# Attention setup: weight loads and weight splitting spread over the sync, scalar, GpSimd and vector engines, and the first loads of the residual stream moved into the setup block

A Trainium2 kernel in raw Bass, reviewed for correctness before it was run.

## The reference

~~~python
import numpy as np
import jax
import jax.numpy as jnp
def _softmax(x, axis=-1):
    return jax.nn.softmax(x, axis=axis)
def _gelu(x):
    return jax.nn.gelu(x, approximate=True)
def _silu(x):
    return jax.nn.silu(x)
def _sigmoid(x):
    return jax.nn.sigmoid(x)
def _layernorm(x, axis=-1, eps=1e-05):
    m = jnp.mean(x, axis=axis, keepdims=True)
    v = jnp.var(x, axis=axis, keepdims=True)
    return (x - m) / jnp.sqrt(v + eps)
def _scatter_add(tgt, idx, src, axis=0):
    return tgt.at[idx].add(src)
def _segment_sum(src, seg, n):
    return jax.ops.segment_sum(src, seg, n)
kernel_name = 'mk_audio_tower_d1_tok_aud1d1024_r4_793f22'
def setup_inputs(seed: int=0):
    np.random.seed(seed)
    _w = jnp.asarray
    def _rec_inputs():
        import jax
        import jax.numpy as jnp
        _rk = jax.random.key(seed)
        x = -9.80646e-05 + 1.00041 * jax.random.normal(jax.random.fold_in(_rk, 1), (16, 4000), jnp.float32)
        return x
    x = _rec_inputs()
    def _L0_tok_setup():
        import jax, jax.numpy as jnp
        import numpy as np
        P = 16
        key = jax.random.key(seed)
        ks = jax.random.split(key, 7)
        B, L = (128, 1024)
        I, H = (512, 256)
        F = 2 * P
        s_in = 1.0 / np.sqrt(F)
        s_mid = 1.0 / np.sqrt(I)
        return {'x': jax.random.normal(ks[0], (B, L), jnp.float32), 'W_h': jax.random.normal(ks[1], (I, F), jnp.float32) * s_in, 'b_h': jax.random.normal(ks[2], (I,), jnp.float32) * s_in, 'W_o': jax.random.normal(ks[3], (H, I), jnp.float32) * s_mid, 'b_o': jax.random.normal(ks[4], (H,), jnp.float32) * s_mid, 'W_r': jax.random.normal(ks[5], (H, F), jnp.float32) * s_in, 'b_r': jax.random.normal(ks[6], (H,), jnp.float32) * s_in}
    _L0_tok_all = _L0_tok_setup()
    _L0_tok_in = {k: v for k, v in _L0_tok_all.items() if k in ('W_h', 'b_h', 'W_o', 'b_o', 'W_r', 'b_r')}
    del _L0_tok_all
    def _L0_attn_setup():
        import math
        import jax, jax.numpy as jnp
        import numpy as np
        D_MODEL = 256
        N_HEADS = 16
        D_K = D_MODEL // N_HEADS
        D_C = 64
        B, S = (2, 512)
        key = jax.random.key(seed)
        ks = jax.random.split(key, 7)
        sd = lambda fan_in: 1.0 / math.sqrt(fan_in)
        return {'x': jax.random.normal(ks[0], (B, S, D_MODEL), dtype=jnp.float32), 'W_dq': jax.random.uniform(ks[1], (D_MODEL, D_C), minval=-sd(D_MODEL), maxval=sd(D_MODEL), dtype=jnp.float32), 'W_uq': jax.random.uniform(ks[2], (D_C, N_HEADS * D_K), minval=-sd(D_C), maxval=sd(D_C), dtype=jnp.float32), 'W_dkv': jax.random.uniform(ks[3], (D_MODEL, D_C), minval=-sd(D_MODEL), maxval=sd(D_MODEL), dtype=jnp.float32), 'W_uk': jax.random.uniform(ks[4], (D_C, N_HEADS * D_K), minval=-sd(D_C), maxval=sd(D_C), dtype=jnp.float32), 'W_uv': jax.random.uniform(ks[5], (D_C, N_HEADS * D_K), minval=-sd(D_C), maxval=sd(D_C), dtype=jnp.float32), 'W_o': jax.random.uniform(ks[6], (N_HEADS * D_K, D_MODEL), minval=-sd(N_HEADS * D_K), maxval=sd(N_HEADS * D_K), dtype=jnp.float32)}
    _L0_attn_all = _L0_attn_setup()
    _L0_attn_in = {k: v for k, v in _L0_attn_all.items() if k in ('W_dq', 'W_uq', 'W_dkv', 'W_uk', 'W_uv', 'W_o')}
    del _L0_attn_all
    def _L0_ffn_setup():
        import jax, jax.numpy as jnp
        import numpy as np
        TOPK = 2
        key = jax.random.key(seed)
        ks = jax.random.split(key, 7)
        B, S, D, E = (4, 1024, 256, 8)
        F = 4 * D
        s = 0.02
        return {'x': jax.random.normal(ks[0], (B, S, D), dtype=jnp.float32), 'router_w': jax.random.normal(ks[1], (D, E), dtype=jnp.float32) * s, 'router_b': jax.random.normal(ks[2], (E,), dtype=jnp.float32) * s, 'w1': jax.random.normal(ks[3], (E, D, F), dtype=jnp.float32) * s, 'b1': jax.random.normal(ks[4], (E, F), dtype=jnp.float32) * s, 'w2': jax.random.normal(ks[5], (E, F, D), dtype=jnp.float32) * s, 'b2': jax.random.normal(ks[6], (E, D), dtype=jnp.float32) * s}
    _L0_ffn_all = _L0_ffn_setup()
    _L0_ffn_in = {k: v for k, v in _L0_ffn_all.items() if k in ('router_w', 'router_b', 'w1', 'b1', 'w2', 'b2')}
    del _L0_ffn_all
    return {'x': x, 'L0_tok_W_h': _L0_tok_in['W_h'], 'L0_tok_b_h': _L0_tok_in['b_h'], 'L0_tok_W_o': _L0_tok_in['W_o'], 'L0_tok_b_o': _L0_tok_in['b_o'], 'L0_tok_W_r': _L0_tok_in['W_r'], 'L0_tok_b_r': _L0_tok_in['b_r'], 'L0_attn_W_dq': _L0_attn_in['W_dq'], 'L0_attn_W_uq': _L0_attn_in['W_uq'], 'L0_attn_W_dkv': _L0_attn_in['W_dkv'], 'L0_attn_W_uk': _L0_attn_in['W_uk'], 'L0_attn_W_uv': _L0_attn_in['W_uv'], 'L0_attn_W_o': _L0_attn_in['W_o'], 'L0_ffn_router_w': _L0_ffn_in['router_w'], 'L0_ffn_router_b': _L0_ffn_in['router_b'], 'L0_ffn_w1': _L0_ffn_in['w1'], 'L0_ffn_b1': _L0_ffn_in['b1'], 'L0_ffn_w2': _L0_ffn_in['w2'], 'L0_ffn_b2': _L0_ffn_in['b2']}
def reference(x, L0_tok_W_h, L0_tok_b_h, L0_tok_W_o, L0_tok_b_o, L0_tok_W_r, L0_tok_b_r, L0_attn_W_dq, L0_attn_W_uq, L0_attn_W_dkv, L0_attn_W_uk, L0_attn_W_uv, L0_attn_W_o, L0_ffn_router_w, L0_ffn_router_b, L0_ffn_w1, L0_ffn_b1, L0_ffn_w2, L0_ffn_b2):
    import jax
    import jax.numpy as jnp
    def _L0_tok_ref(x, W_h, b_h, W_o, b_o, W_r, b_r):
        import jax, jax.numpy as jnp
        import numpy as np
        P = 16
        B, L = x.shape
        pad = -L % P
        mask = jnp.ones_like(x)
        if pad > 0:
            x = jnp.pad(x, ((0, 0), (pad, 0)))
            mask = jnp.pad(mask, ((0, 0), (pad, 0)))
        xp = x.reshape(B, -1, P)
        mp = mask.reshape(B, -1, P)
        x_cat = jnp.concatenate([xp, mp], axis=-1)
        hid = jax.nn.silu(jnp.einsum('bnf,if->bni', x_cat, W_h) + b_h)
        out = jnp.einsum('bni,hi->bnh', hid, W_o) + b_o
        res = jnp.einsum('bnf,hf->bnh', x_cat, W_r) + b_r
        return out + res
    def _L0_attn_ref(x, W_dq, W_uq, W_dkv, W_uk, W_uv, W_o):
        import math
        import jax, jax.numpy as jnp
        import numpy as np
        D_MODEL = 256
        N_HEADS = 16
        D_K = D_MODEL // N_HEADS
        D_C = 64
        B, S = (2, 512)
        Bx, Sx, _ = x.shape
        c_q = x @ W_dq
        Q = (c_q @ W_uq).reshape(Bx, Sx, N_HEADS, D_K)
        c_kv = x @ W_dkv
        K = (c_kv @ W_uk).reshape(Bx, Sx, N_HEADS, D_K)
        V = (c_kv @ W_uv).reshape(Bx, Sx, N_HEADS, D_K)
        scores = jnp.einsum('bqhd,bkhd->bhqk', Q, K) / math.sqrt(D_K)
        causal = jnp.tril(jnp.ones((Sx, Sx), dtype=bool))
        scores = jnp.where(causal, scores, -jnp.inf)
        attn = jax.nn.softmax(scores, axis=-1)
        out = jnp.einsum('bhqk,bkhd->bqhd', attn, V).reshape(Bx, Sx, N_HEADS * D_K)
        return out @ W_o
    def _L0_ffn_ref(x, router_w, router_b, w1, b1, w2, b2):
        import jax, jax.numpy as jnp
        import numpy as np
        TOPK = 2
        E = w1.shape[0]
        logits = jnp.einsum('bsd,de->bse', x, router_w) + router_b
        probs = jax.nn.softmax(logits, axis=-1)
        topv, topi = jax.lax.top_k(probs, TOPK)
        gates = jnp.sum(jax.nn.one_hot(topi, E, dtype=x.dtype) * topv[..., None], axis=-2)
        out = jnp.zeros_like(x)
        for e in range(E):
            h = jax.nn.gelu(jnp.einsum('bsd,df->bsf', x, w1[e]) + b1[e], approximate=False)
            y = jnp.einsum('bsf,fd->bsd', h, w2[e]) + b2[e]
            out = out + gates[..., e:e + 1] * y
        return out
    h = _L0_tok_ref(x, L0_tok_W_h, L0_tok_b_h, L0_tok_W_o, L0_tok_b_o, L0_tok_W_r, L0_tok_b_r)
    h = h + _L0_attn_ref(_layernorm(h, axis=-1), L0_attn_W_dq, L0_attn_W_uq, L0_attn_W_dkv, L0_attn_W_uk, L0_attn_W_uv, L0_attn_W_o)
    h = h + _L0_ffn_ref(_layernorm(h, axis=-1), L0_ffn_router_w, L0_ffn_router_b, L0_ffn_w1, L0_ffn_b1, L0_ffn_w2, L0_ffn_b2)
    return h
_drawn_inputs = setup_inputs
def setup_inputs(seed=0):
    import zlib
    import numpy as np
    out = dict(_drawn_inputs(seed))
    spreads = {}
    factors = {'L0_attn_W_dq': 8.0,
     'L0_attn_W_uq': 8.0,
     'L0_attn_W_uk': 8.0,
     'L0_ffn_router_w': 2.71,
     'L0_ffn_router_b': 8.0,
     'L0_ffn_w1': 2.696,
     'L0_ffn_b1': 23.314,
     'L0_ffn_b2': 8.0}
    for name, (base, spread) in spreads.items():
        noise = np.random.default_rng([zlib.crc32(name.encode()), seed]).standard_normal(out[name].shape)
        drawn = base * np.exp(spread * noise) if base else spread * noise
        out[name] = jnp.asarray(drawn.astype(out[name].dtype))
    for name, factor in factors.items():
        out[name] = (out[name] * factor).astype(out[name].dtype)
    return out
~~~

## The kernel before

This version passed the check below.

Parts that the change does not touch are left out, as marked.

~~~python
from contextlib import ExitStack
import concourse.bass as bass
from concourse import mybir
F32 = mybir.dt.float32
F32R = mybir.dt.float32r
BF16 = mybir.dt.bfloat16
I32 = mybir.dt.int32
U32 = mybir.dt.uint32
ALU = mybir.AluOpType
ACT = mybir.ActivationFunctionType
AX = mybir.AxisListType
B, L = 16, 4000
PATCH = 16
S = L // PATCH
TT = S // 2
NT = B * S // TT
NTOK = B * S
D = 256
DC = D // 128
I = 512
IC = I // 128
H, DK = 16, 16
LOW = 64
NG = H // 4
E, F, TOPK = 8, 1024, 2
FC = F // 128
EPS = 1e-5
NEG = -1e30
SCALE = float(DK) ** -0.5
XT_TERMS = 6 * PATCH
KX = XT_TERMS + 3
ROWS = 256
RP = ROWS // 128
REGION = 4256
NTILE = (NTOK * TOPK + E * (ROWS - 1)) // ROWS
PW = 272
W16 = NTILE + 2
def build(nc, x, W_h, b_h, tW_o, b_o, W_r, b_r, W_dq, W_uq, W_dkv, W_uk, W_uv, aW_o,
          router_w, router_b, w1, b1, w2, b2, out):
    with ExitStack() as ctx:
        def sem(name):
            return ctx.enter_context(nc.semaphore(name))
        def sb(name, shape, dt, c=ctx):
            return c.enter_context(nc.sbuf_tensor(name, shape, dt))
        acc = nc.dram_tensor("acc", (NTOK + ROWS, D), F32, kind="Internal").ap()
        rows = nc.dram_tensor("rows", (E * REGION + ROWS, PW), F32, kind="Internal").ap()
        ps = ctx.enter_context(nc.psum_tensor("ps", [128, 8, 512], F32))
        w1s = sb("w1s", [128, E, DC, 2, F], BF16)
        w2s = sb("w2s", [128, E, FC, 2, D], BF16)
        b1s = sb("b1s", [128, E, FC], F32)
# ... lines 51 to 58 left out
def tokenizer(env, ctx):
    nc, ps, ident, identb = env["nc"], env["ps"], env["ident"], env["identb"]
    x, W_h, b_h, tW_o, b_o, W_r, b_r = (env[k] for k in ("x", "W_h", "b_h", "tW_o", "b_o", "W_r", "b_r"))
    acc, w1, w2, b1, w1s, w2s, b1s = (env[k] for k in ("acc", "w1", "w2", "b1", "w1s", "w2s", "b1s"))
    sem = env["sem"]
    NJ = IC + DC
    with ExitStack() as own:
        def sb(name, shape, dt):
            return own.enter_context(nc.sbuf_tensor(name, shape, dt))
# ... lines 68 to 73 left out
        bin_ = sb("bin", [128, NJ], F32)
        bout = sb("bout", [128, DC], F32)
        bsum = sb("bsum", [128, NJ], F32)
        bres = sb("bres", [128, NJ], F32)
        won = sb("won", [128, DC, I], F32)
        xt = sb("xt", [KX, NT * TT], BF16)
        wt = sb("wt", [KX, NJ * 128], BF16)
# ... lines 81 to 92 left out
        def load_w(sp, e, u):
            src = (w1 if u == 0 else w2)[bass.ds(e, 1), :, :]
            sp.dma_start(wraw[u][:, :].rearrange("p (c n) -> p c n", c=DC if u == 0 else FC),
                         src.rearrange("o (c p) n -> p (o c) n", p=128)).then_inc(w_loaded[u], 16)
        def split3(dve, src, rest, dst, terms):
            for k in range(3):
                first = terms[k][0]
                dve.tensor_copy(dst(first), src if k == 0 else rest)
                dve.drain()
                for t in terms[k][1:]:
                    dve.tensor_copy(dst(t), dst(first))
                if k < 2:
                    dve.tensor_tensor(rest, src if k == 0 else rest, dst(first), ALU.subtract)
                dve.drain()
        with nc.Block() as block:
            @block.sync
            def _(sp):
# ... lines 110 to 119 left out
                sp.wait_ge(consts, 1)
                sp.dma_start(acc[NTOK:NTOK + ROWS, :].rearrange("(t p) d -> p t d", p=128), zrow[:, :, :]).then_inc(zero_out, 16)
                sp.wait_ge(zero_out, 16)
            @block.scalar
# ... lines 124 to 191 left out
        with nc.Block() as block:
            @block.sync
            def _(sp):
                def pair(e, last):
                    for u in range(2):
# ... lines 197 to 200 left out
                        sp.wait_ge(h_ready, 2 * e + u + 1)
                        sp.dma_start(acc[bass.ds((2 * e + u) * S, S), :].rearrange("(t p) d -> p t d", p=TT),
                                     hout[u][:, :, :]).then_inc(h_stored[u], 16)
                with sp.Fori(0, E - 1) as e:
# ... lines 205 to 209 left out
            def _(act):
                def pair(e, first):
                    for u in range(2):
# ... lines 213 to 217 left out
                        act.wait_ge(w_loaded[u], (e + 1) * 16)
                        ws, c = (w1s, DC) if u == 0 else (w2s, FC)
                        act.copy(ws[:, bass.ds(e, 1), :, 0, :].rearrange("p o c n -> p (o c) n"),
                                 wraw[u][:, :].rearrange("p (c n) -> p c n", c=c)).then_inc(w_high, 1)
                pair(0, True)
# ... lines 223 to 225 left out
            def _(dve):
                def pair(e, first):
                    for u in range(2):
                        dve.wait_ge(w_high, 2 * e + u + 1)
                        ws, c = (w1s, DC) if u == 0 else (w2s, FC)
                        dve.tensor_tensor(ws[:, bass.ds(e, 1), :, 1, :].rearrange("p o c n -> p (o c) n"),
                                          wraw[u][:, :].rearrange("p (c n) -> p c n", c=c),
                                          ws[:, bass.ds(e, 1), :, 0, :].rearrange("p o c n -> p (o c) n"),
                                          ALU.subtract).then_inc(w_low, 1)
                        dve.wait_ge(h_ps, 2 * e + u + 1)
                        if not first:
# ... lines 237 to 243 left out
            def _(pe):
                def hidden(s, u):
                    for c in range(IC):
                        mm = pe.matmul(ps[:, 2 * u + c // 2, (c % 2) * S:(c % 2 + 1) * S],
                                       wt[:, c * 128:(c + 1) * 128], xt[:, bass.ds(s * S, S)], start=True, stop=True)
                    mm.then_inc(hid_ps, 1)
                def output(s, u, first):
                    if not first:
                        pe.wait_ge(h_ready, s - 1)
                    for t in range(2):
                        o = ps[0:TT, 4 + u, t * D:(t + 1) * D]
                        pe.matmul(o, xt[:, bass.ds(s * S + t * TT, TT)], wt[:, IC * 128:NJ * 128],
                                  start=True, stop=False)
                        if t == 0:
# ... lines 258 to 273 left out
def attention(env):
    nc, ps, ident, identb, sem = env["nc"], env["ps"], env["ident"], env["identb"], env["sem"]
    W_dq, W_uq, W_dkv, W_uk, W_uv, aW_o = (env[k] for k in ("W_dq", "W_uq", "W_dkv", "W_uk", "W_uv", "aW_o"))
    router_w, router_b, acc, rows = (env[k] for k in ("router_w", "router_b", "acc", "rows"))
    count, region0 = env["count"], env["region0"]
    HALF = TT + 1
    BS = HALF + S
    MAXROW = 3 * DK
    BQ, BK, BSC, BST, BO_, BM = 0, 1, 2, 4, 6, 7
    BR = BS + 2 * E
    LAST = B - 1
    with ExitStack() as own:
        def sb(name, shape, dt):
            return own.enter_context(nc.sbuf_tensor(name, shape, dt))
        wd = sb("wd", [128, DC, 2, 2, LOW], F32)
        wuh = [sb(f"wuh{k}", [128, H // 2, 2, 4, DK], F32R) for k in range(2)]
        wul = [sb(f"wul{k}", [128, H // 2, 2, 4, DK], F32R) for k in range(2)]
        wvh, wvl = sb("wvh", [128, D], F32R), sb("wvl", [128, D], F32R)
        wo = sb("wo", [128, DC, D], F32)
        rw = sb("rw", [128, DC, E], F32)
        rb = sb("rb", [TT, 1, E], F32)
        ccol = sb("ccol", [128, 4], F32)
        s_q, s_k, s_c, k_one = (ccol[:, j:j + 1] for j in range(4))
# ... lines 297 to 302 left out
        tok_i = sb("tok_i", [TT, 2], I32)
        token = sb("token", [TT, 2], F32)
        reg_i = sb("reg_i", [128, E], I32)
        minus_half = sb("minus_half", [TT, 2], F32)
        h_ln = sb("h_ln", [TT, 2, D], F32)
        h_new = sb("h_new", [TT, 2, D], F32)
        st6 = sb("st6", [TT, 2, 2, 6], F32)
        mv = sb("mv", [TT, 2, 2, 2], F32)
        var_e = sb("var_e", [TT, 2, 2], F32)
        rstd = sb("rstd", [TT, 2, 2], F32)
        less_mean = sb("less_mean", [TT, 2, 2], F32)
        shift = sb("shift", [TT, 2, 2], F32)
        xn = sb("xn", [TT, 2, D], F32)
        xnt = sb("xnt", [128, DC, S], F32)
        cs = sb("cs", [128, 2, S], F32R)
        q_r, k_r = sb("q_r", [128, 2, S], F32R), sb("k_r", [128, 2, S], F32R)
        c_r = q_r
        qs = sb("qs", [128, NG, 2, S], F32R)
        ks = sb("ks", [128, NG, 2, S], F32R)
        v = sb("v", [TT, 2, H, DK + 1], F32)
        mx = sb("mx", [TT, 2, 4], F32)
        mxt = sb("mxt", [TT, 2, 2, 2, LOW], F32)
        p_all = sb("p", [128, 2, 4, BS], F32)
        p = p_all[0:TT]
        setup_part = p_all[:, :, :, :].rearrange("p a h n -> p (a h n)")
        wu = setup_part[:, 0:3 * D].rearrange("p (k n) -> p k n", n=D)
        crow = setup_part[0:1, 3 * D:3 * D + 512].rearrange("p (k n) -> p k n", n=128)
        os_ = sb("os", [128, NG, S], F32)
        rden = sb("rden", [TT, 2, H], F32)
        on = xn
        ont = xnt
        x2t = sb("x2t", [128, DC, S], F32)
        pay = sb("pay", [TT, 2, PW], F32)
        lg = sb("lg", [TT, 2, E], F32)
        lgx = sb("lgx", [TT, 2, E], F32)
        ex = sb("ex", [TT, 2, E], F32)
        small = sb("small", [TT, 4, 2], F32)
        top = sb("top", [TT, 2, 8], F32)
        topi = sb("topi", [TT, 2, 8], U32)
        topf = sb("topf", [TT, 2, 2], F32)
        hot = sb("hot", [TT, 2, 2, E], F32)
        hotb = sb("hotb", [TT, 2, E], BF16)
        rank = sb("rank", [TT, 2, E], F32)
        slotf = sb("slotf", [TT, 2, 2], F32)
        slot = sb("slot", [TT, 2, 2], I32)
        bw_in, rb_in, ccol_in = sem("bw_in"), sem("rb_in"), sem("ccol_in")
        zeroed, consts_ready, crow_ready, weights_split = (
            sem("zeroed"), sem("consts_ready"), sem("crow_ready"), sem("weights_split"))
        with nc.Block() as block:
            @block.sync
            def _(sp):
                for c in range(DC):
                    for k, w in enumerate((W_dq, W_dkv)):
                        for r in range(2):
                            sp.dma_start(wd[:, c, k, r, :], w[c * 128:(c + 1) * 128, :]).then_inc(bw_in, 16)
                for k, w in enumerate((W_uq, W_uk, W_uv)):
                    for r in range(2):
                        sp.dma_start(wu[r * LOW:(r + 1) * LOW, k, :], w).then_inc(bw_in, 16)
                sp.dma_start(wo[:, :, :], aW_o.rearrange("(c p) n -> p c n", p=128)).then_inc(bw_in, 16)
                sp.dma_start(rw[:, :, :], router_w.rearrange("(c p) n -> p c n", p=128)).then_inc(bw_in, 16)
                sp.dma_start(rb[:, 0, :], router_b.rearrange("(o e) -> o e", o=1).broadcast_to([TT, E])).then_inc(rb_in, 16)
                sp.wait_ge(crow_ready, 1)
                with nc.allow_non_contiguous_dma(reason="512 factors, once"):
                    for j in range(4):
                        sp.dma_start(ccol[:, j:j + 1], crow[0:1, j, :]).then_inc(ccol_in, 16)
                sp.wait_ge(ccol_in, 64)
            @block.gpsimd
            def _(pool):
                for m in (mask_q, mask_k, ones):
                    pool.memset(m[:, :] if m is ones else m[:, :, :], 1.0 if m is ones else 0.0)
                pool.memset(below[:, :], 1.0)
                pool.memset(mxt[:, :, :, :, :], 0.0)
                pool.memset(v[:, :, :, :], 0.0)
                pool.memset(minus_half[:, :], -0.5)
                pool.memset(pay[:, :, :], 0.0)
                pool.iota(iota_i[:, :], pattern=[[1, E]], base=0, channel_multiplier=0)
                pool.iota(tok_i[:, :], pattern=[[TT, 2]], base=0, channel_multiplier=1)
                pool.iota(reg_i[:, :], pattern=[[REGION, E]], base=0, channel_multiplier=0)
                pool.drain()
                pool.affine_select(out=mask_q[:, :, :], in_=mask_q[:, :, :], compare_op=ALU.is_ge, fill=NEG, base=0,
                                   pattern=[[1, 2], [-1, HALF]], channel_multiplier=1)
                pool.affine_select(out=mask_k[:, :, :], in_=mask_k[:, :, :], compare_op=ALU.is_ge, fill=NEG, base=0,
                                   pattern=[[-1, 2], [1, HALF]], channel_multiplier=-1)
                pool.affine_select(out=below[:, :], in_=below[:, :], compare_op=ALU.is_gt, fill=0.0, base=0,
                                   pattern=[[1, TT]], channel_multiplier=-1)
                pool.memset(v[:, :, :, DK:DK + 1], 1.0)
                pool.tensor_copy(iota_e[:, 0, :], iota_i[:, :])
                pool.tensor_copy(token[:, :], tok_i[:, :])
                pool.tensor_copy(region0[:, :], reg_i[:, :])
                pool.tensor_copy(count[:, :], reg_i[:, :])
                pool.drain()
            @block.vector
            def _(dve):
                dve.memset(ps[:, BO_, 0:S], 0.0)
                dve.memset(crow[:, :, :], 0.0)
                for w in (*wuh, *wul):
                    dve.memset(w[:, :, :, :, :].bitcast(F32), 0.0)
                dve.memset(wvl[:, :].bitcast(F32), 0.0)
                dve.drain()
                for a in range(2):
                    o = a * LOW
                    dve.memset(crow[:, 0, o + DK:o + 2 * DK], -1.0)
                    dve.memset(crow[:, 1, o + 2 * DK:o + 3 * DK], -1.0)
                    dve.memset(crow[:, 1, o + MAXROW:o + MAXROW + 2], 1.0)
                    dve.memset(crow[:, 3, o + MAXROW:o + MAXROW + 2], 1.0)
                dve.memset(crow[:, 2, LOW:128], -1.0)
                dve.drain()
                dve.nop().then_inc(crow_ready, 1)
                dve.wait_ge(bw_in, 16 * (4 * DC + 8))
                for k in range(2):
                    src = wu[:, k, :].rearrange("p (h a d) -> p h a d", a=2, d=DK)
                    for r in range(3):
                        dve.tensor_copy(wuh[k][:, :, :, r, :], src)
                    dve.drain()
                    for r in range(3):
                        dve.tensor_tensor(wul[k][0:LOW, :, :, r, :], src[0:LOW], wuh[k][0:LOW, :, :, 0, :],
                                          ALU.subtract)
                dve.tensor_copy(wvh[:, :], wu[:, 2, :])
                dve.drain()
                dve.tensor_tensor(wvl[0:LOW, :], wu[0:LOW, 2, :], wvh[0:LOW, :], ALU.subtract)
                dve.drain()
                dve.wait_ge(rb_in, 16)
        q_ps, k_ps, q_round, k_round, q_split, k_split = (
            sem("q_ps"), sem("k_ps"), sem("q_round"), sem("k_round"), sem("q_split"), sem("k_split"))
        s_ps, max_read, max_rows, max_ps, q_aug = (
            sem("s_ps"), sem("max_read"), sem("max_rows"), sem("max_ps"), sem("q_aug"))
        st_ps, exp_done, pv_ps, o_read = sem("st_ps"), sem("exp_done"), sem("pv_ps"), sem("o_read")
        v_ps, v_ready, c_ps, c_round, c_split = sem("v_ps"), sem("v_ready"), sem("c_ps"), sem("c_round"), sem("c_split")
        turn_o_ps, o_normed, turn_n_ps, on_turned, ao_ps, h_done = (
            sem("turn_o_ps"), sem("o_normed"), sem("turn_n_ps"), sem("on_turned"), sem("ao_ps"), sem("h_done"))
        h_kept = sem("h_kept")
        ln1_var, ln1_ready, xn_ready, xt_ps, xn_turned = (
            sem("ln1_var"), sem("ln1_ready"), sem("xn_ready"), sem("xn_ps"), sem("xn_turned"))
        ln2_var, ln2_ready, x2_ready, x2_ps, x2_turned = (
            sem("ln2_var"), sem("ln2_ready"), sem("x2_ready"), sem("x2_ps"), sem("x2_turned"))
        lg_ps, lg_ready, lg_exp, hot_ready, rank_ps, slots_ready = (
            sem("lg_ps"), sem("lg_ready"), sem("lg_exp"), sem("hot_ready"), sem("rank_ps"), sem("slots_ready"))
        rank_read = sem("rank_read")
        ln_loaded, res_loaded, scattered = sem("ln_loaded"), sem("res_loaded"), sem("scattered")
        def seq_rows(b):
            return acc[bass.ds(b * S, S), :].rearrange("(t p) d -> p t d", p=TT)
        with nc.Block() as block:
            @block.sync
            def _(sp):
                def load_ln(b):
                    sp.dma_start(h_ln[:, :, :], seq_rows(b)).then_inc(ln_loaded, 16)
                def load_res(b, first):
                    if not first:
                        sp.wait_ge(h_kept, 16 * b)
                        sp.wait_ge(x2_ready, b)
                    sp.dma_start(h_new[:, :, :], seq_rows(b)).then_inc(res_loaded, 16)
                def keep(b):
                    sp.wait_ge(h_done, b + 1)
                    sp.dma_start(seq_rows(b), h_new[:, :, :]).then_inc(h_kept, 16)
                load_ln(0)
                load_res(0, True)
                sp.wait_ge(xn_ready, 1)
                load_ln(1)
                sp.wait_ge(xn_ready, 2)
                load_ln(2)
                def ahead(b):
                    sp.wait_ge(xn_ready, b + 2)
                    load_ln(b + 2)
                ahead(1)
                keep(0)
                with sp.Fori(2, LAST) as b:
                    ahead(b)
                    load_res(b - 1, False)
                    keep(b - 1)
                for b in (LAST - 1, LAST):
                    load_res(b, False)
                    keep(b)
                sp.wait_ge(h_kept, 16 * B)
            @block.scalar
            def _(act):
                def exps(n, g, q):
                    act.wait_ge(st_ps, 2 * n + q + 1)
                    act.activation(p[:, g % 2, 2 * q:2 * q + 2, :], ps[0:TT, BST:BST + 2, 0:BS],
                                   ACT.Exp, scale=SCALE).then_inc(exp_done, 1)
                def round_qk(m, g):
                    act.wait_ge(q_ps, m + 1)
                    act.activation(q_r[:, :, :].rearrange("p a n -> p (a n)"), ps[:, BQ, 0:2 * S],
                                   ACT.Copy).then_inc(q_round, 1)
                    act.wait_ge(k_ps, m + 1)
                    act.activation(k_r[:, :, :].rearrange("p a n -> p (a n)"), ps[:, BK, 0:2 * S],
                                   ACT.Identity, bias=k_one).then_inc(k_round, 1)
                def round_c(b):
                    act.wait_ge(c_ps, b + 1)
                    act.activation(c_r[:, :, :].rearrange("p a n -> p (a n)"), ps[:, BM, 0:2 * S],
                                   ACT.Copy).then_inc(c_round, 1)
                def copy_v(b, first):
                    act.wait_ge(v_ps, b + 1)
                    if not first:
                        act.wait_ge(pv_ps, NG * b)
                    act.copy(v[:, :, :, 0:DK], ps[0:TT, BM, :].rearrange("p (t h d) -> p t h d", t=2, d=DK)
                             ).then_inc(v_ready, 1)
                def copy_o(n, g):
                    act.wait_ge(pv_ps, n + 1)
                    act.copy(os_[:, g, :], ps[:, BO_, 0:S]).then_inc(o_read, 1)
                def copy_turned(ready, b, dst, done):
                    act.wait_ge(ready, b + 1)
                    act.copy(dst[:, :, :].rearrange("p c n -> p (c n)"), ps[:, BM, 0:2 * S]).then_inc(done, 1)
                def exp_logits(b):
                    act.wait_ge(lg_ready, b + 1)
                    act.activation(ex[:, :, :], lgx[:, :, :], ACT.Exp).then_inc(lg_exp, 1)
                def normalise(h, k, dst, done):
                    for t in range(2):
                        ins = act.activation(dst[:, t, 0:D], h[:, t, :], ACT.Identity, bias=shift[:, k, t:t + 1],
                                             scale=rstd[:, k, t:t + 1])
                    ins.then_inc(done, 1)
                def ln1(b, turned=None, n=0):
                    act.wait_ge(ln1_ready, b + 1)
                    if turned is not None:
                        act.wait_ge(turned, n)
                    normalise(h_ln, 0, xn, xn_ready)
                def ln2(b, first=False):
                    act.wait_ge(ln2_ready, b + 1)
                    if not first:
                        act.wait_ge(scattered, 64 * b)
                    normalise(h_new, 1, pay, x2_ready)
                ln1(0)
                copy_turned(xt_ps, 0, xnt, xn_turned)
# ... lines 525 to 583 left out
            def _(pool):
# ... lines 585 to 589 left out
                def scatter(placed):
                    pool.wait_ge(ln1_var, 1)
                    pool.wait_ge(slots_ready, placed)
                    for t in range(2):
                        for k in range(2):
                            pool.indirect_dma_start(
                                out=rows[:, :], out_offset=bass.IndirectOffsetOnAxis(ap=slot[:, t, k:k + 1], axis=0),
                                in_=pay[:, t, :], in_offset=None).then_inc(scattered, 16)
                for b in range(4):
                    factors(b, 0, ln1_var, ln1_ready)
# ... lines 600 to 607 left out
                scatter(B)
                pool.wait_ge(scattered, 64 * B)
            @block.vector
            def _(dve):
                def split(out, r, factor, src, done):
                    dve.scalar_tensor_tensor(out=out, in0=r, scalar=factor, in1=src,
                                             op0=ALU.mult, op1=ALU.add).then_inc(done, 1)
                def split_qk(m, g):
# ... lines 616 to 632 left out
                def rows_of_max(m):
# ... lines 634 to 637 left out
                    dve.scalar_tensor_tensor(out=mxt[:, :, :, :, MAXROW + 1], in0=m4, scalar=-1.0,
                                             in1=mxt[:, :, :, :, MAXROW], op0=ALU.mult,
                                             op1=ALU.subtract).then_inc(max_rows, 1)
                def augment(n, g):
                    dve.wait_ge(max_ps, n + 1)
                    o = qs[:, g, :, :].rearrange("p a n -> p (a n)")
                    dve.tensor_tensor(o, ps[:, BQ, 0:2 * S], o, ALU.add).then_inc(q_aug, 1)
                def norm_o(b, t):
                    dve.wait_ge(turn_o_ps, 2 * b + t + 1)
                    o = ps[0:TT, BM, :].rearrange("p (h c) -> p h c", c=32)
                    dve.reciprocal(rden[:, t, :], o[:, :, DK])
                    dve.drain()
                    dve.tensor_tensor(on[:, t, :].rearrange("p (h c) -> p h c", c=DK), o[:, :, 0:DK],
                                      rden[:, t, :].unsqueeze(2).broadcast_to([TT, H, DK]),
                                      ALU.mult).then_inc(o_normed, 1)
                def stats(h, k, done):
# ... lines 654 to 661 left out
                def ln1_stats(b):
                    dve.wait_ge(ln_loaded, 16 * b + 16)
                    stats(h_ln, 0, ln1_var)
                def add_res(b, first):
                    dve.wait_ge(ao_ps, b + 1)
                    dve.wait_ge(res_loaded, 16 * b + 16)
                    if not first:
                        dve.wait_ge(h_kept, 16 * b)
                    dve.tensor_tensor(h_new[:, :, :].rearrange("p t d -> p (t d)"), ps[0:TT, BM, :],
                                      h_new[:, :, :].rearrange("p t d -> p (t d)"), ALU.add).then_inc(h_done, 1)
                def ln2_stats():
                    dve.drain()
                    stats(h_new, 1, ln2_var)
                def logits(b):
                    dve.wait_ge(lg_ps, b + 1)
                    dve.tensor_tensor(lg[:, :, :], ps[0:TT, BSC, BS:BS + 2 * E].rearrange("p (t e) -> p t e", e=E),
                                      rb[:, :, :].broadcast_to([TT, 2, E]), ALU.add)
                    dve.drain()
                    for t in range(2):
                        dve.max(top[:, t, :], lg[:, t, :])
                    dve.drain()
                    dve.tensor_tensor(lgx[:, :, :], lg[:, :, :], top[:, :, 0:1].broadcast_to([TT, 2, E]),
                                      ALU.subtract).then_inc(lg_ready, 1)
                def choose(b):
                    for t in range(2):
# ... lines 687 to 690 left out
                    for k in range(2):
                        dve.tensor_tensor(hot[:, k, :, :], iota_e[:, :, :].broadcast_to([TT, 2, E]),
                                          topf[:, :, k:k + 1].broadcast_to([TT, 2, E]), ALU.is_equal)
                    dve.drain()
                    dve.tensor_tensor(hotb[:, :, :], hot[:, 0, :, :], hot[:, 1, :, :], ALU.add).then_inc(hot_ready, 1)
                def gates(b):
# ... lines 697 to 701 left out
                    dve.tensor_tensor(ex[:, :, :], ex[:, :, :],
                                      small[:, 1, :].unsqueeze(2).broadcast_to([TT, 2, E]), ALU.mult)
                    dve.drain()
                    dve.tensor_tensor(pay[:, :, D:D + E], ex[:, :, :], hotb[:, :, :], ALU.mult)
# ... lines 706 to 708 left out
                def take_ranks(b):
                    dve.wait_ge(rank_ps, b + 1)
                    dve.tensor_tensor(rank[:, :, :],
                                      ps[0:TT, BSC, BR:BR + 2 * E].rearrange("p (t e) -> p t e", e=E),
                                      count[0:TT, :].unsqueeze(1).broadcast_to([TT, 2, E]), ALU.add)
                    dve.drain()
                    dve.tensor_tensor(count[:, :], count[:, :], ps[:, BSC, BR + 2 * E:BR + 3 * E],
# ... lines 716 to 724 left out
                for b in range(2):
                    if b:
                        dve.wait_ge(xn_ready, b)
                    ln1_stats(b)
                    if b == 0:
# ... lines 730 to 801 left out
            def _(pe):
                def project(m, g):
                    for k, bank, done in ((0, BQ, q_ps), (1, BK, k_ps)):
                        for r in range(2):
                            o = ps[:, bank, r * S:(r + 1) * S]
                            w = 2 * g + r
                            pe.matmul(o, wuh[k][:, w, :, :, :].rearrange("p a r d -> p (a r d)"), cs[:, k, :],
                                      start=True, stop=False)
                            mm = pe.matmul(o, wul[k][:, w, :, :, :].rearrange("p a r d -> p (a r d)"), cs[:, k, :],
                                           start=False, stop=True)
                        mm.then_inc(done, 1)
                def masked(bank, mask, parts):
# ... lines 814 to 816 left out
                    for lhs, rhs, o in parts:
                        mm = pe.matmul(o, lhs, rhs, start=False, stop=True, skip_group_check=True)
                    return mm
                def scores(m, g, q):
                    for a in range(2):
                        rr = slice(a * LOW, (a + 1) * LOW)
                        mm = masked(BSC + a, mask_q, [
                            (qs[rr, g, q, 0:TT], ks[rr, g, q, 0:HALF], ps[0:TT, BSC + a, 0:HALF]),
                            (qs[rr, g, q, TT:S], ks[rr, g, q, :], ps[0:TT, BSC + a, HALF:BS])])
                    mm.then_inc(s_ps, 1)
                def scores_t(n, g, q):
                    for a in range(2):
                        rr = slice(a * LOW, (a + 1) * LOW)
                        mm = masked(BST + a, mask_k, [
                            (ks[rr, g, q, 0:TT], qs[rr, g, q, :], ps[0:TT, BST + a, 0:S]),
                            (ks[rr, g, q, TT:S], qs[rr, g, q, S - HALF:S], ps[0:TT, BST + a, S:BS])])
                    mm.then_inc(st_ps, 1)
                def values(n, g):
                    for j in range(4):
                        h = 4 * g + j
                        o = ps[32 * j:32 * j + DK + 1, BO_, 0:S]
                        pe.matmul(o, v[:, 0, h, :], p[:, g % 2, j, 0:S], start=True, stop=False,
                                  skip_group_check=True)
# ... lines 840 to 848 left out
                def values_of(b):
                    for t in range(2):
                        o = ps[0:TT, BM, t * D:(t + 1) * D]
                        c = cs[:, 1, t * TT:(t + 1) * TT]
                        pe.matmul(o, c, wvh[:, :], start=True, stop=False)
                        mm = pe.matmul(o, c, wvl[:, :], start=False, stop=True)
                    mm.then_inc(v_ps, 1)
                def compress(b):
                    for k in range(2):
                        for c in range(DC):
                            mm = pe.matmul(ps[:, BM, k * S:(k + 1) * S],
                                           wd[:, c, k, :, :].rearrange("p r l -> p (r l)"), xnt[:, c, :],
                                           start=c == 0, stop=c == DC - 1)
                    mm.then_inc(c_ps, 1)
                def turn(src, done):
                    for c in range(DC):
                        for t in range(2):
# ... lines 866 to 885 left out
                def ranks():
# ... lines 887 to 891 left out
                    pe.matmul(o[2], ones[:, :], hotb[:, 1, :], start=False, stop=True).then_inc(rank_ps, 1)
                pe.wait_ge(xn_ready, 1)
                turn(xn, xt_ps)
                pe.wait_ge(xn_turned, 1)
                compress(0)
                pe.wait_ge(xn_ready, 2)
                pe.wait_ge(c_split, 1)
                turn(xn, xt_ps)
# ... lines 900 to 916 left out
                def body(b, before, last):
                    back1, back2 = before > 0, before > 1
                    for d in range(NG):
# ... lines 920 to 937 left out
                        if d == 1 and back2:
                            if last:
                                pe.wait_ge(v_ready, B)
                            pe.wait_ge(x2_ready, b - 1)
                            turn(pay, x2_ps)
                        if d == 2 and back1:
# ... lines 944 to 985 left out
                        if d == 3 and not last:
                            if back1:
                                pe.wait_ge(h_done, b)
                            else:
                                pe.wait_ge(c_split, b + 2)
                            pe.wait_ge(xn_ready, b + 3)
                            turn(xn, xt_ps)
                for b in range(3):
# ... lines 994 to 996 left out
                body(LAST, 3, True)
                pe.wait_ge(x2_ready, LAST)
                pe.wait_ge(h_done, LAST)
                turn(pay, x2_ps)
# ... lines 1001 to 1015 left out
                out_proj()
                pe.wait_ge(x2_ready, B)
                pe.wait_ge(h_done, B)
                turn(pay, x2_ps)
# ... lines 1020 to 1024 left out
def experts(env):
# ... lines 1026 to 1028 left out
    SPARE = E * REGION
    STEPS = NTOK // ROWS + 1
    with ExitStack() as own:
        def sb(name, shape, dt):
            return own.enter_context(nc.sbuf_tensor(name, shape, dt))
# ... lines 1034 to 1152 left out
        BT, BH, BY = 0, 1, 5
        JB = 512 // ROWS
        HC = FC // 2
        LOOPED = (NTILE - 2) // 2
# ... lines 1157 to 1160 left out
        with nc.Block() as block:
# ... lines 1162 to 1184 left out
            def _(act):
# ... lines 1186 to 1199 left out
                high_x(1, 1)
                def step(i, u, first=False, ahead=2):
                    if ahead:
                        if not first:
# ... lines 1204 to 1215 left out
            def _(dve):
                def low_x(i, u):
                    dve.wait_ge(x_high, i + 1)
                    dve.tensor_tensor(xs[u][:, :, 1, :], ps[:, BT, 0:DC * ROWS].rearrange("p (c n) -> p c n", c=DC),
                                      xs[u][:, :, 0, :], ALU.subtract).then_inc(x_split, 1)
                def meta(i, u):
                    e = dve.value_load(table[0:1, 1, bass.ds(i, 1)], min_val=0, max_val=E - 1)
# ... lines 1223 to 1225 left out
                def split_h(i, u):
                    for q in range(2):
# ... lines 1228 to 1231 left out
                        dve.tensor_tensor(hs[u][:, a:b, 1, :], hg[u][:, a:b, :], hs[u][:, a:b, 0, :],
                                          ALU.subtract).then_inc(h_split, 1)
                def result(i, u, first):
                    e = dve.value_load(table[0:1, 1, bass.ds(i, 1)], min_val=0, max_val=E - 1)
# ... lines 1236 to 1249 left out
                meta(1, 1)
                def step(i, u, first=False, ahead=2):
                    if ahead:
                        if not (first and u == 0):
# ... lines 1254 to 1288 left out
            def _(pe):
# ... lines 1290 to 1311 left out
                def down(i, u, e, first):
# ... lines 1313 to 1322 left out
                    mm.then_inc(y_ps, 1)
                def step(i, u, e, e_next, first=False, ahead=2):
                    if ahead:
                        up(i + 1, 1 - u, e_next)
# ... lines 1327 to 1343 left out
_INS = ["x", "L0_tok_W_h", "L0_tok_b_h", "L0_tok_W_o", "L0_tok_b_o", "L0_tok_W_r", "L0_tok_b_r",
        "L0_attn_W_dq", "L0_attn_W_uq", "L0_attn_W_dkv", "L0_attn_W_uk", "L0_attn_W_uv", "L0_attn_W_o",
        "L0_ffn_router_w", "L0_ffn_router_b", "L0_ffn_w1", "L0_ffn_b1", "L0_ffn_w2", "L0_ffn_b2"]
def kernel(**inputs):
# ... lines 1348 to 1352 left out
    for name in _INS:
        a = _np.ascontiguousarray(inputs[name])
        arrays[f"in_{name}"] = a
        args.append(nc.dram_tensor(f"in_{name}", a.shape, mybir.dt.from_np(a.dtype), kind="ExternalInput").ap())
    args.append(nc.dram_tensor("out_0", (B, S, D), F32, kind="ExternalOutput").ap())
# ... lines 1358 to 1361 left out
~~~

## The change

The setup block of the attention stage is rearranged to take less time. The scalar engine now issues the projection, output and router loads on its own DMA queue and makes the rounded high parts of the up-projections. The vector engine computes only the low parts, and GpSimd zeroes just the slices nobody else writes. The first layer-norm load and the first residual load are issued in the setup block, so they are already under way when the main block starts.

~~~diff
--- before.py
+++ after.py
@@ -344,31 +344,53 @@
         hotb = sb("hotb", [TT, 2, E], BF16)
         rank = sb("rank", [TT, 2, E], F32)
         slotf = sb("slotf", [TT, 2, 2], F32)
         slot = sb("slot", [TT, 2, 2], I32)
-        bw_in, rb_in, ccol_in = sem("bw_in"), sem("rb_in"), sem("ccol_in")
-        zeroed, consts_ready, crow_ready, weights_split = (
-            sem("zeroed"), sem("consts_ready"), sem("crow_ready"), sem("weights_split"))
+        up_in, proj_in, ccol_in = sem("up_in"), sem("proj_in"), sem("ccol_in")
+        crow_ready, up_zeroed, up_high = sem("crow_ready"), sem("up_zeroed"), sem("up_high")
+        ln_loaded, res_loaded, scattered = sem("ln_loaded"), sem("res_loaded"), sem("scattered")
+        def seq_rows(b):
+            return acc[bass.ds(b * S, S), :].rearrange("(t p) d -> p t d", p=TT)
+        def load_ln(sp, b):
+            sp.dma_start(h_ln[:, :, :], seq_rows(b)).then_inc(ln_loaded, 16)
+        def load_res(sp, b):
+            sp.dma_start(h_new[:, :, :], seq_rows(b)).then_inc(res_loaded, 16)
         with nc.Block() as block:
             @block.sync
             def _(sp):
-                for c in range(DC):
-                    for k, w in enumerate((W_dq, W_dkv)):
-                        for r in range(2):
-                            sp.dma_start(wd[:, c, k, r, :], w[c * 128:(c + 1) * 128, :]).then_inc(bw_in, 16)
+                load_ln(sp, 0)
                 for k, w in enumerate((W_uq, W_uk, W_uv)):
                     for r in range(2):
-                        sp.dma_start(wu[r * LOW:(r + 1) * LOW, k, :], w).then_inc(bw_in, 16)
-                sp.dma_start(wo[:, :, :], aW_o.rearrange("(c p) n -> p c n", p=128)).then_inc(bw_in, 16)
-                sp.dma_start(rw[:, :, :], router_w.rearrange("(c p) n -> p c n", p=128)).then_inc(bw_in, 16)
-                sp.dma_start(rb[:, 0, :], router_b.rearrange("(o e) -> o e", o=1).broadcast_to([TT, E])).then_inc(rb_in, 16)
+                        sp.dma_start(wu[r * LOW:(r + 1) * LOW, k, :], w).then_inc(up_in, 16)
                 sp.wait_ge(crow_ready, 1)
                 with nc.allow_non_contiguous_dma(reason="512 factors, once"):
                     for j in range(4):
                         sp.dma_start(ccol[:, j:j + 1], crow[0:1, j, :]).then_inc(ccol_in, 16)
+                load_res(sp, 0)
                 sp.wait_ge(ccol_in, 64)
+            @block.scalar
+            def _(act):
+                for k, w in enumerate((W_dq, W_dkv)):
+                    for r in range(2):
+                        act.dma_start(wd[:, :, k, r, :], w.rearrange("(c p) l -> p c l", p=128)).then_inc(proj_in, 16)
+                act.dma_start(wo[:, :, :], aW_o.rearrange("(c p) n -> p c n", p=128)).then_inc(proj_in, 16)
+                act.dma_start(rw[:, :, :], router_w.rearrange("(c p) n -> p c n", p=128)).then_inc(proj_in, 16)
+                act.dma_start(rb[:, 0, :], router_b.rearrange("(o e) -> o e", o=1).broadcast_to([TT, E])).then_inc(proj_in, 16)
+                act.wait_ge(up_in, 96)
+                for k in range(2):
+                    for r in range(3):
+                        cp = act.activation(wuh[k][:, :, :, r, :],
+                                            wu[:, k, :].rearrange("p (h a d) -> p h a d", a=2, d=DK), ACT.Copy)
+                    cp.then_inc(up_high, 1)
+                act.activation(wvh[:, :], wu[:, 2, :], ACT.Copy).then_inc(up_high, 1)
+                act.wait_ge(proj_in, 16 * 7)
             @block.gpsimd
             def _(pool):
+                for w in (*wuh, *wul):
+                    pool.memset(w[:, :, :, 3, :].bitcast(F32), 0.0)
+                for w in wul:
+                    pool.memset(w[LOW:128, :, :, 0:3, :].bitcast(F32), 0.0)
+                pool.memset(wvl[LOW:128, :].bitcast(F32), 0.0)
                 for m in (mask_q, mask_k, ones):
                     pool.memset(m[:, :] if m is ones else m[:, :, :], 1.0 if m is ones else 0.0)
                 pool.memset(below[:, :], 1.0)
                 pool.memset(mxt[:, :, :, :, :], 0.0)
@@ -392,13 +414,9 @@
                 pool.tensor_copy(count[:, :], reg_i[:, :])
                 pool.drain()
             @block.vector
             def _(dve):
-                dve.memset(ps[:, BO_, 0:S], 0.0)
                 dve.memset(crow[:, :, :], 0.0)
-                for w in (*wuh, *wul):
-                    dve.memset(w[:, :, :, :, :].bitcast(F32), 0.0)
-                dve.memset(wvl[:, :].bitcast(F32), 0.0)
                 dve.drain()
                 for a in range(2):
                     o = a * LOW
                     dve.memset(crow[:, 0, o + DK:o + 2 * DK], -1.0)
@@ -407,22 +425,18 @@
                     dve.memset(crow[:, 3, o + MAXROW:o + MAXROW + 2], 1.0)
                 dve.memset(crow[:, 2, LOW:128], -1.0)
                 dve.drain()
                 dve.nop().then_inc(crow_ready, 1)
-                dve.wait_ge(bw_in, 16 * (4 * DC + 8))
+                dve.memset(ps[:, BO_, 0:S], 0.0)
                 for k in range(2):
-                    src = wu[:, k, :].rearrange("p (h a d) -> p h a d", a=2, d=DK)
+                    dve.wait_ge(up_high, k + 1)
                     for r in range(3):
-                        dve.tensor_copy(wuh[k][:, :, :, r, :], src)
-                    dve.drain()
-                    for r in range(3):
-                        dve.tensor_tensor(wul[k][0:LOW, :, :, r, :], src[0:LOW], wuh[k][0:LOW, :, :, 0, :],
-                                          ALU.subtract)
-                dve.tensor_copy(wvh[:, :], wu[:, 2, :])
-                dve.drain()
+                        dve.tensor_tensor(wul[k][0:LOW, :, :, r, :],
+                                          wu[0:LOW, k, :].rearrange("p (h a d) -> p h a d", a=2, d=DK),
+                                          wuh[k][0:LOW, :, :, 0, :], ALU.subtract)
+                dve.wait_ge(up_high, 3)
                 dve.tensor_tensor(wvl[0:LOW, :], wu[0:LOW, 2, :], wvh[0:LOW, :], ALU.subtract)
                 dve.drain()
-                dve.wait_ge(rb_in, 16)
         q_ps, k_ps, q_round, k_round, q_split, k_split = (
             sem("q_ps"), sem("k_ps"), sem("q_round"), sem("k_round"), sem("q_split"), sem("k_split"))
         s_ps, max_read, max_rows, max_ps, q_aug = (
             sem("s_ps"), sem("max_read"), sem("max_rows"), sem("max_ps"), sem("q_aug"))
@@ -437,41 +451,31 @@
             sem("ln2_var"), sem("ln2_ready"), sem("x2_ready"), sem("x2_ps"), sem("x2_turned"))
         lg_ps, lg_ready, lg_exp, hot_ready, rank_ps, slots_ready = (
             sem("lg_ps"), sem("lg_ready"), sem("lg_exp"), sem("hot_ready"), sem("rank_ps"), sem("slots_ready"))
         rank_read = sem("rank_read")
-        ln_loaded, res_loaded, scattered = sem("ln_loaded"), sem("res_loaded"), sem("scattered")
-        def seq_rows(b):
-            return acc[bass.ds(b * S, S), :].rearrange("(t p) d -> p t d", p=TT)
         with nc.Block() as block:
             @block.sync
             def _(sp):
-                def load_ln(b):
-                    sp.dma_start(h_ln[:, :, :], seq_rows(b)).then_inc(ln_loaded, 16)
-                def load_res(b, first):
-                    if not first:
-                        sp.wait_ge(h_kept, 16 * b)
-                        sp.wait_ge(x2_ready, b)
-                    sp.dma_start(h_new[:, :, :], seq_rows(b)).then_inc(res_loaded, 16)
                 def keep(b):
                     sp.wait_ge(h_done, b + 1)
                     sp.dma_start(seq_rows(b), h_new[:, :, :]).then_inc(h_kept, 16)
-                load_ln(0)
-                load_res(0, True)
-                sp.wait_ge(xn_ready, 1)
-                load_ln(1)
-                sp.wait_ge(xn_ready, 2)
-                load_ln(2)
                 def ahead(b):
                     sp.wait_ge(xn_ready, b + 2)
-                    load_ln(b + 2)
+                    load_ln(sp, b + 2)
+                def residual(b):
+                    sp.wait_ge(h_kept, 16 * b)
+                    sp.wait_ge(x2_ready, b)
+                    load_res(sp, b)
+                ahead(-1)
+                ahead(0)
                 ahead(1)
                 keep(0)
                 with sp.Fori(2, LAST) as b:
                     ahead(b)
-                    load_res(b - 1, False)
+                    residual(b - 1)
                     keep(b - 1)
                 for b in (LAST - 1, LAST):
-                    load_res(b, False)
+                    residual(b)
                     keep(b)
                 sp.wait_ge(h_kept, 16 * B)
             @block.scalar
             def _(act):
~~~

## The check

The check is the build for the chip, then a run in the instruction-level simulator with its race detector on. The run must end, and the outputs must be finite and agree with the reference within bounds. The ways it can end:

A. it passes
B. a data race: two accesses to the same memory (SBUF, PSUM or DRAM) that nothing orders, a PSUM bank conflict among them
C. a semaphore race: a wait that different increments can meet, or an increment or clear that is not ordered with a wait and can change what the wait sees
D. deadlock or hang: instructions wait on each other for ever, whether the build finds the cycle, the simulator stops, or the run times out
E. NaN or inf turns up in an output or on the way
F. wrong values: finite, but they differ from the reference by more than the check allows
G. a read of memory that was never written or still holds another tile's data, or an access out of bounds
H. the build refuses the kernel: no space, an operand or instruction that the hardware rules do not allow, or a check of the builder such as low-precision accumulation
I. the chip stops the program with an error

## The review, before the run

**Weight split, `wuh`/`wul`/`wvh`/`wvl` (riskiest).** Three engines now write these tensors, and `up_zeroed` is declared but never used, so the writes must be disjoint or ordered.
- `wuh[k]`: scalar writes slices `r` = 0..2 on all 128 partitions. GpSimd writes only `w[:, :, :, 3, :]`. These are disjoint and cover the tensor.
- `wul[k]`: GpSimd writes slice 3 everywhere, plus `w[LOW:128, :, :, 0:3, :]`. Vector writes partitions 0..63, slices 0..2. These are disjoint and complete.
- `wvl`: GpSimd writes 64..127 and vector writes 0..63. `wvh`: scalar writes all of it.

No two engines write the same byte, so the dropped whole-tensor memset needs no replacement semaphore. The writes do interleave in the free dimension, so only a checker that compares bounding ranges would object.

**Order of `wu` → `wuh` → `wul`.** Six DMAs of 16 give 96, and scalar waits `act.wait_ge(up_in, 96)`. Each `cp.then_inc(up_high, 1)` sits on the last of three copies in one in-order engine. Vector waits for 1, 2 and then 3, and all three increments come from scalar. Vector's own reads of `wu` are ordered through the same chain.

Scalar's block ends on a wait rather than a drain. Its last write (`wvh`) is still covered, because vector passes `up_high` 3 and then drains before the block ends.

**Other loads.** Scalar issues 2·2 + 3 = 7 DMAs and waits `16 * 7`. The main block reads `wd`, `wo`, `rw` and `rb` after the end of the setup block. The old code already relied on that join, since there vector alone waited for these loads. `wd[:, :, k, r, :]` is [128, 2, 64], as is the rearranged source.

**Early `load_ln(sp, 0)` and `load_res(sp, 0)`.**
- Neither is waited for in setup. The semaphores live on, and the consumers still wait `ln_loaded` 16·b+16 and `res_loaded` 16·b+16.
- Nothing in setup touches `h_ln` or `h_new`.
- The `acc` rows come from the tokenizer, whose `h_stored` semaphores attention never waits on. The old version therefore already needed the tokenizer to finish its stores itself. Those lines are not shown.

**Sync schedule.** `ahead(-1)`, `ahead(0)` and `ahead(1)` wait `xn_ready` 1, 2, 3 and load sequences 1, 2, 3, exactly as before. `residual(b)` keeps both waits, and the loop trips are unchanged. The final trip still loads index 16, which is rows 4000..4249 of the 4256 in `acc`.

**`crow`, `ccol` and reuse of `p`.** `crow` is columns 768..1279 and `wu` is 0..767, so they do not overlap. Vector drains before `crow_ready`, and sync waits `ccol_in` 64. All reads of `wu` and `crow` end in the setup block, before the exps write `p`.

**PSUM.** The memset of bank `BO_` moved later within vector's stream and precedes the final drain. No other engine uses PSUM in this block.

**Deadlock.** Sync issues all six `up_in` loads before waiting on `crow_ready`. Vector raises `crow_ready` before waiting on scalar. There is no cycle.

**Build rules.** Both inputs of each vector subtract start at partition 0. The widest new memset has four free dimensions, as the existing `mxt` memset does. GpSimd touches no PSUM. A scalar Copy into F32R already exists for `q_r`, though here its result feeds a matmul directly. No visible line uses a removed semaphore.

**Numerics.** The low part is still source minus the stored high part, so the rounding is compensated as before.

The place deserving least trust is the unsynchronised, interleaved filling of `wuh` and `wul`. The byte ranges close it.

Chances: A 90%, B 4%, C 1%, D 1%, E 0.5%, F 1%, G 0.5%, H 2%, I 0%.

Forecast: A

## The result

The version failed with a data race.

~~~text
RaceCondition: Serialization hazard (Pool instruction with Q7 core 4 writing SBUF partitions 64-79 then Pool instruction with Q7 core 0 writing SBUF partitions 64-79): the earlier instruction is Pool instruction #14 and engine Pool is only synchronized with Pool instructions through #10 when the current instruction issues; two Q7 cores both reading, or both writing, the same 16 SBUF partitions at the same time can corrupt data and hang the Pool engine (seen on trn2 hardware). Make the Pool engine wait for the earlier instruction's completion before it issues the current one.
Earlier instruction:
I-571 :  PL Memset out=[dt.float32@wul1_set+48:[[1024, 128], [64, 16], [1, 16]]] mode=Const constant=0 
Current instruction:
I-572 :  PL Memset out=[dt.float32@wul0_set+65536:[[1024, 64], [64, 16], [1, 48]]] mode=Const constant=0 
~~~

## The repair

A later version passed the same check. Against the failing version:

~~~diff
--- before.py
+++ after.py
@@ -381,21 +381,18 @@
                         cp = act.activation(wuh[k][:, :, :, r, :],
                                             wu[:, k, :].rearrange("p (h a d) -> p h a d", a=2, d=DK), ACT.Copy)
                     cp.then_inc(up_high, 1)
                 act.activation(wvh[:, :], wu[:, 2, :], ACT.Copy).then_inc(up_high, 1)
                 act.wait_ge(proj_in, 16 * 7)
             @block.gpsimd
             def _(pool):
                 for w in (*wuh, *wul):
                     pool.memset(w[:, :, :, 3, :].bitcast(F32), 0.0)
-                for w in wul:
-                    pool.memset(w[LOW:128, :, :, 0:3, :].bitcast(F32), 0.0)
-                pool.memset(wvl[LOW:128, :].bitcast(F32), 0.0)
                 for m in (mask_q, mask_k, ones):
                     pool.memset(m[:, :] if m is ones else m[:, :, :], 1.0 if m is ones else 0.0)
                 pool.memset(below[:, :], 1.0)
                 pool.memset(mxt[:, :, :, :, :], 0.0)
                 pool.memset(v[:, :, :, :], 0.0)
                 pool.memset(minus_half[:, :], -0.5)
                 pool.memset(pay[:, :, :], 0.0)
                 pool.iota(iota_i[:, :], pattern=[[1, E]], base=0, channel_multiplier=0)
                 pool.iota(tok_i[:, :], pattern=[[TT, 2]], base=0, channel_multiplier=1)
@@ -421,18 +418,21 @@
                     o = a * LOW
                     dve.memset(crow[:, 0, o + DK:o + 2 * DK], -1.0)
                     dve.memset(crow[:, 1, o + 2 * DK:o + 3 * DK], -1.0)
                     dve.memset(crow[:, 1, o + MAXROW:o + MAXROW + 2], 1.0)
                     dve.memset(crow[:, 3, o + MAXROW:o + MAXROW + 2], 1.0)
                 dve.memset(crow[:, 2, LOW:128], -1.0)
                 dve.drain()
                 dve.nop().then_inc(crow_ready, 1)
                 dve.memset(ps[:, BO_, 0:S], 0.0)
+                for w in wul:
+                    dve.memset(w[LOW:128, :, :, 0:3, :].bitcast(F32), 0.0)
+                dve.memset(wvl[LOW:128, :].bitcast(F32), 0.0)
                 for k in range(2):
                     dve.wait_ge(up_high, k + 1)
                     for r in range(3):
                         dve.tensor_tensor(wul[k][0:LOW, :, :, r, :],
                                           wu[0:LOW, k, :].rearrange("p (h a d) -> p h a d", a=2, d=DK),
                                           wuh[k][0:LOW, :, :, 0, :], ALU.subtract)
                 dve.wait_ge(up_high, 3)
                 dve.tensor_tensor(wvl[0:LOW, :], wu[0:LOW, 2, :], wvh[0:LOW, :], ALU.subtract)
                 dve.drain()
~~~

## Which parts matter

Each of these was run through the same check:

- only the part of the repair at lines 390 to 392 (from `for w in wul:`) of the failing version: read memory that it had not written, or went out of bounds ("RuntimeError: Attempt to read data for sbuf tensor wul0 (id: 37) accessed memory that's potentially conflicting with /   - xst (line 67, ")
- only the part of the repair at lines 430 to 430 (from `for k in range(2):`) of the failing version: failed with a data race, as before

## Why

**The fault.** The GpSimd block of the setup now runs these lines back to back, with no `pool.drain()` or wait between them:

`pool.memset(w[:, :, :, 3, :].bitcast(F32), 0.0)` for the four tensors in `(*wuh, *wul)`, then `pool.memset(w[LOW:128, :, :, 0:3, :].bitcast(F32), 0.0)` for the two in `wul`, then `pool.memset(wvl[LOW:128, :].bitcast(F32), 0.0)`.

The first group starts at partition 0 and covers 128 partitions. The second group starts at `LOW` = 64 and covers 64 partitions.

GpSimd consists of eight Q7 cores. By the tool's message, a core's share is counted from the instruction's start partition. In an instruction that starts at partition 0, partitions 64–79 belong to core 4. In one that starts at partition 64, the same partitions belong to core 0. Program order on the Pool queue does not make one core wait for another.

**The message, by arithmetic.** One row of `wul` is 8·2·4·16 = 1024 elements.
- I-571 writes `wul1` from offset 48 = 3·16, which is slice 3, over 128 partitions. It is the fourth and last trip of the first loop.
- I-572 writes `wul0` from offset 65536 = 64·1024, over 64 partitions, in runs of 48 = 3·16. It is the first trip of the second loop.

I-571 is named as Pool instruction #14, and the engine is synchronised only through #10. The four unsynchronised instructions #11 to #14 match the four trips of the first loop. Core 0 can finish partitions 0–15 of I-571 and start writing partitions 64–79 for I-572 while core 4 is still writing there for I-571.

The bytes do not overlap, since even the tensors differ. The hazard is two cores writing the same group of 16 partitions at once.

Read by the same rule, the next memsets on Pool (`mask_q`, `mask_k`, `ones`) would meet it the other way round, going from start 64 back to start 0, if their tensors reach partition 64; their declarations are not shown. No message shown names such a pair.

**The repair.** It has two halves.
- Deleting the three partition-64 memsets from the Pool block (lines 390 to 392) removes the hazard. The Pool writes left in view there start at partition 0, so each core keeps its own partitions.
- Adding the same memsets to the vector block (at line 430) keeps the zeros. They touch partitions 64–127, and the vector subtracts write partitions 0–63. The final `dve.drain()` covers both.

The runs of parts show that both halves are needed. With only the deletion, the simulator refuses a read of `wul0` that conflicts with `xst`: slices 0..2 of partitions 64–127 are never written, and `project` reads all 128 partitions of `wul[k]`. With only the addition, the Pool memsets remain and the check still reports a data race.

This is a cure, because the conflicting pair of Pool instructions no longer exists. The early loads, the scalar DMA queue, the `up_high` chain and the moved PSUM memset are unchanged in the passing version and played no part.

**What is not settled.** The full text of the addition-only failure is not shown. There, Pool and vector also write the same bytes with nothing ordering them, so that report may name a different pair.

A Pool wait on completion before the partition-64 group and again after it would follow the message's own advice; not run.

## On a chip

It could do harm. The tool message says that two Q7 cores writing the same 16 partitions at once can corrupt data and hang the Pool engine, "seen on trn2 hardware". The Trainium skill's "GPSIMD Engine Reference" states that consecutive Pool instructions are not a barrier between the cores, but the case it measured is a stale read; this kernel was not run on a chip.

## The review in hindsight

The step that went wrong is the conclusion drawn from the byte table, "so only a checker that compares bounding ranges would object". Its premise, "No two engines write the same byte", holds, but the conclusion treats byte overlap between different engines as the only thing to order. It takes for granted that one engine's own instructions are safe in program order. Pool was never compared with itself.

The code showed the pattern before any run. Memsets over `w[:, ...]` from partition 0 are followed directly by memsets over `w[LOW:128, ...]` from partition 64, in one Pool stream with no drain between. The Trainium skill's "GPSIMD Engine Reference" warns that each core starts the next instruction as soon as its own share is done. That should have prompted the question of which core serves partitions 64–79 in each memset. That the shares count from the start partition is made plain only by the tool message.

The review did pick the right area, "the unsynchronised, interleaved filling of `wuh` and `wul`". It then closed it with "The byte ranges close it", which cannot answer a hazard that goes by core and partition group. The byte ranges of its disjointness table and its `up_high` chain are kept in the later passing version, with the partition-64 memsets moved from GpSimd to vector.

## What to carry to other kernels

When memsets or copies move to GpSimd, list the start partition of every Pool instruction in order. Moving the off-zero pieces to the vector engine passed here, but dropping them without a replacement left unwritten bytes for the matmul to read.
